# A change to a kernel

A Trainium2 kernel in raw Bass. Each change is traced through the code before it is run; then its result is given, and at the end why.

## The inputs

From the reference program:

~~~python
kernel_name = 'mk_adaln_d1_jaxref_r8_395dfc'
_drawn_inputs = setup_inputs
def setup_inputs(seed: int=0):
    np.random.seed(seed)
    _w = jnp.asarray
    def _L0_attn_setup():
        import jax, jax.numpy as jnp
        import numpy as np
        HEADS = 16
        KV_HEADS = 4
        DIM_HEAD = 64
        SCALE = DIM_HEAD ** (-0.5)
        def _rotate_half(x):
            x1, x2 = jnp.split(x, 2, axis=-1)
            return jnp.concatenate((-x2, x1), axis=-1)
        def _rope_freqs(n, d):
            inv_freq = 1.0 / 10000.0 ** (jnp.arange(0, d, 2, dtype=jnp.float32) / d)
            freqs = jnp.einsum('i,j->ij', jnp.arange(n, dtype=jnp.float32), inv_freq)
            return jnp.concatenate((freqs, freqs), axis=-1)
        key = jax.random.key(seed)
        ks = jax.random.split(key, 4)
        b, n, dim = (2, 256, 128)
        inner = HEADS * DIM_HEAD
        s = dim ** (-0.5)
        return {'x': jax.random.normal(ks[0], (b, n, dim), jnp.float32), 'Wq': jax.random.normal(ks[1], (dim, inner), jnp.float32) * s, 'Wkv': jax.random.normal(ks[2], (dim, DIM_HEAD * KV_HEADS * 2), jnp.float32) * s, 'Wo': jax.random.normal(ks[3], (inner, dim), jnp.float32) * s, 'bo': jnp.zeros((dim,), jnp.float32)}
    _L0_attn_in = _L0_attn_setup()
    def _L0_ffn_setup():
        import jax, jax.numpy as jnp
        import numpy as np
        def _binarize(w):
            alpha = jax.lax.stop_gradient(jnp.mean(jnp.abs(w), axis=1, keepdims=True))
            bw = alpha * jnp.sign(w)
            return w + jax.lax.stop_gradient(bw - w)
        key = jax.random.key(seed)
        k1, k2, k3, k4, k5 = jax.random.split(key, 5)
        D, H = (128, 512)
        x = jax.random.normal(k1, (64, 196, D), dtype=jnp.float32)
        w1 = jax.random.normal(k2, (H, D), dtype=jnp.float32) * 0.02
        b1 = jax.random.normal(k3, (H,), dtype=jnp.float32) * 0.02
        w2 = jax.random.normal(k4, (D, H), dtype=jnp.float32) * 0.02
        b2 = jax.random.normal(k5, (D,), dtype=jnp.float32) * 0.02
        return {'x': x, 'w1': w1, 'b1': b1, 'w2': w2, 'b2': b2}
    _L0_ffn_in = _L0_ffn_setup()
    _L0_c = _w((lambda *s: np.random.randn(*s).astype(np.float32) * 0.05)(16, 128))
    _L0_wmod = _w((lambda *s: np.random.randn(*s).astype(np.float32) * 0.05)(128, 6 * 128) * 128 ** (-0.5))
    _d = {'L0_attn_x': _L0_attn_in['x'], 'L0_attn_Wq': _L0_attn_in['Wq'], 'L0_attn_Wkv': _L0_attn_in['Wkv'], 'L0_attn_Wo': _L0_attn_in['Wo'], 'L0_attn_bo': _L0_attn_in['bo'], 'L0_ffn_w1': _L0_ffn_in['w1'], 'L0_ffn_b1': _L0_ffn_in['b1'], 'L0_ffn_w2': _L0_ffn_in['w2'], 'L0_ffn_b2': _L0_ffn_in['b2'], 'L0_c': _L0_c, 'L0_wmod': _L0_wmod}
    _x0 = _d['L0_attn_x']
    _d['L0_attn_x'] = jax.random.normal(jax.random.fold_in(jax.random.key(seed), 1), (16, 256, 128), dtype=_x0.dtype)
    del _x0
    return _d
def setup_inputs(seed=0):
    import zlib
    import numpy as np
    out = dict(_drawn_inputs(seed))
    spreads = {'L0_attn_bo': (0.0, 0.325)}
    factors = {'L0_ffn_w1': 6.708, 'L0_ffn_b1': 8.0, 'L0_ffn_w2': 6.502, 'L0_ffn_b2': 8.0}
    for name, (base, spread) in spreads.items():
        noise = np.random.default_rng([zlib.crc32(name.encode()), seed]).standard_normal(out[name].shape)
        drawn = base * np.exp(spread * noise) if base else spread * noise
        out[name] = jnp.asarray(drawn.astype(out[name].dtype))
    for name, factor in factors.items():
        out[name] = (out[name] * factor).astype(out[name].dtype)
    return out
~~~

## The kernel

This version passes the check below. Parts that the changes do not touch are left out, as marked.

~~~python
from contextlib import ExitStack
import numpy as np
import concourse.bass as bass
from concourse import mybir
F32 = mybir.dt.float32
F32R = mybir.dt.float32r
ALU = mybir.AluOpType
ACT = mybir.ActivationFunctionType
AX = mybir.AxisListType
P = 128
B, N, D = 16, 256, 128
C = N // P
HEADS, KV, DH = 16, 4, 64
GROUP = HEADS // KV
INNER = HEADS * DH
PAIRS = HEADS // 2
QK = HEADS + KV
WIDE = (HEADS + 2 * KV) * DH
FF = 512
# ... lines 20 to 36 stand in the diff
QKV_ORDER = [(0, 2), (1, 2), (0, 0), (1, 0), (0, 1), (1, 1)]
def unit_banks():
    banks, turn = [], 0
    for _, u in ALL_UNITS:
        if u == ("yT", 1):
            banks.append(first_half)
            assert turn - first_turn < 4
            continue
        if u == ("yT", 0):
            first_half, first_turn = turn % 4, turn
        banks.append(turn % 4)
        turn += 1
    return banks
UNIT_BANK = unit_banks()
TAIL_BANK = {u: (u[1] % 2 if u[0] == "bc" else int(u[0] == "zT")) for u in OUT_UNITS}
# ... lines 52 to 58 stand in the diff
        self.number = 2 * t + odd if isinstance(t, int) else None
    def __getattr__(self, name):
        return self.holds.get(name, False)
    def count(self, per, more, batch=0):
        return self.t * (2 * per) + (per * (self.odd + batch) + more)
    def batch(self, ahead):
        return self.t * 2 + (self.odd + ahead)
    def par(self, ahead):
        return (self.odd + ahead) % 2
def attention_steps(eng, body):
    body(Step(-1, 1, prep=True, norm=True))
    body(Step(0, 0, attn=True, prep=True, norm=True))
    with eng.Fori(0, B // 2 - 2) as t:
        body(Step(t, 1, attn=True, prep=True, out=True, norm=True))
        body(Step(t, 2, attn=True, prep=True, out=True, norm=True))
    body(Step(B // 2 - 2, 1, attn=True, prep=True, out=True, norm=True))
    body(Step(B // 2 - 2, 2, attn=True, prep=True, out=True, norm=True))
    body(Step(B // 2 - 1, 1, attn=True, out=True))
    body(Step(B // 2, 0, out=True, tail=True))
def mlp_steps(eng, body, first=False):
# ... lines 79 to 81 left out
    if first:
# ... lines 83 to 92 left out
        mlp_step(n // 2, n % 2)
def has(st, u):
    return st.out if u in OUT_UNITS else st.attn if u in LATE_UNITS else st.prep
def ahead(u):
# ... lines 97 to 111 stand in the diff
    return [u[1:] for _, u in units(st, s if end else s - 1) if u[0] == "qkv"]
def nth_unit(st, place):
    mine = sum(has(st, u) for _, u in ALL_UNITS[:place + 1])
    every, late, out = len(ALL_UNITS), len(LATE_UNITS), len(OUT_UNITS)
    first = every - out - late
    if st.number == -1:
        return mine
    if st.number == 0:
        return first + mine
    if st.tail:
        return first + (every - out) + (B - 2) * every + late + out + mine
    return st.count(every, first + (every - out) - every + mine)
def bank(st, place):
    return TAIL_BANK[ALL_UNITS[place][1]] if st.tail else UNIT_BANK[place]
def last_in_bank(st, place):
    for k in range(place - 1, -1, -1):
        if has(st, ALL_UNITS[k][1]) and bank(st, k) == bank(st, place):
            return ALL_UNITS[k][1], 0
    if st.number == -1:
        return None
    before = Step(0, 0, prep=not st.tail, attn=st.number != 0, out=st.number != 0)
    for k in range(len(ALL_UNITS) - 1, -1, -1):
        if UNIT_BANK[k] == bank(st, place) and has(before, ALL_UNITS[k][1]):
            assert st.tail or ALL_UNITS[k][1] not in OUT_UNITS
            return ALL_UNITS[k][1], 1
def adaln_layer(nc, x, wq, wkv, wo, bo, w1, b1, w2, b2, c, wmod, cos, sin, out):
    ctx = ExitStack()
    with ctx:
        def sb(name, shape, dt=F32):
            return ctx.enter_context(nc.sbuf_tensor(name, shape, dt))
        def sem(name):
            return ctx.enter_context(nc.semaphore(name))
        ident = sb("ident", [P, P])
        ident_r = sb("ident_r", [P, P], F32R)
        minus_half = sb("minus_half", [P, C])
        xa = sb("xa", [P, B, C, D])
        w_all = sb("w_all", [P, WIDE])
        w_hi = sb("w_hi", [P, WIDE], F32R)
        w_lo = sb("w_lo", [P, WIDE], F32R)
        wo_sb = sb("wo_sb", [P, PAIRS, D])
        cos_sb = sb("cos_sb", [P, C, DH])
        sin_sb = sb("sin_sb", [P, C, DH])
        w1_sb = sb("w1_sb", [P, KF, D])
        w2_sb = sb("w2_sb", [P, FF])
        alpha1 = sb("alpha1", [P, KF])
        alpha2 = sb("alpha2", [P, 1])
        b1_sb = sb("b1_sb", [P, KF])
        b2_sb = sb("b2_sb", [P, 1])
        bo_sb = sb("bo_sb", [P, 1])
# ... lines 161 to 167 stand in the diff
        ga_bo = sb("ga_bo", [P, B])
        gb_alpha = sb("gb_alpha", [P, B])
        gb_b2 = sb("gb_b2", [P, B])
        stats = sb("stats", [P, C, 6])
        pause = sb("pause", [P, 1])
        mean_var = sb("mean_var", [P, C, 2])
        var_eps = sb("var_eps", [P, C])
        rstd = sb("rstd", [P, C])
        xn = sb("xn", [P, C, D])
        h_t = sb("h_t", [P, N])
        h_hi = [sb(f"h_hi{i}", [P, N], F32R) for i in range(2)]
        h_lo = [sb(f"h_lo{i}", [P, N], F32R) for i in range(2)]
        rot_a = [sb(f"rot_a{i}", [P, 8, DH]) for i in range(2)]
        rot_b = [sb(f"rot_b{i}", [P, 8, DH]) for i in range(2)]
        rot_sum = [sb(f"rot_sum{i}", [P, 8, DH]) for i in range(2)]
        qk_rot = sb("qk_rot", [P, C, QK, 2, DH], F32R)
        v_hi = [sb(f"v_hi{i}", [P, C, KV, DH + 1], F32R) for i in range(2)]
        v_lo = [sb(f"v_lo{i}", [P, C, KV, DH + 1], F32R) for i in range(2)]
        k_hi2 = [sb(f"k_hi2{i}", [P, KV, N], F32R) for i in range(2)]
# ... lines 187 to 192 stand in the diff
        probs_lo = [sb(f"probs_lo{i}", [P, C, 2, N], F32R) for i in range(2)]
        o_un = sb("o_un", [DH + 1, PAIRS, 2, N])
        sums = sb("sums", [P, 16])
        recip = sb("recip", [P, 16])
        recip_hi = sb("recip_hi", [P, 16], F32R)
        recip_lo = sb("recip_lo", [P, 16], F32R)
        recip_parts = [sb(f"recip_parts{i}", [P, N], F32R) for i in range(2)]
        select = sb("select", [P, PAIRS, DH], F32R)
        o_t = sb("o_t", [P, PAIRS, N])
        z_sb = sb("z_sb", [P, N])
        s1t = sb("s1t", [P, KF, P], F32R)
        sign1 = probs[0][:, 0, :, :].rearrange("p h (k d) -> p (h k) d", k=2)
        sign2 = probs[0][:, 1, :, :].rearrange("p h i -> p (h i)")
        s2t = w_all[:, 0:FF].rearrange("p (k f) -> p k f", k=KF)
# ... lines 207 to 213 stand in the diff
        score_ps, o_ps, unit_ps = banks("score_ps", 2), banks("o_ps", 2), banks("unit_ps", 4)
        mlp_xt_ps, mlp_zt_ps, ff1_ps = score_ps[0], score_ps[1], [unit_ps[2:4], unit_ps[0:2]]
        x0_in, x_in, wq_in, wo_in, rope_in = sem("x0_in"), sem("x_in"), sem("wq_in"), sem("wo_in"), sem("rope_in")
        c_in, wmod_in, ffw_in, bias_in = sem("c_in"), sem("wmod_in"), sem("ffw_in"), sem("bias_in")
        consts_ready, ident_zero, ident_ready = sem("consts_ready"), sem("ident_zero"), sem("ident_ready")
        w_hi_ready, w_lo_ready = sem("w_hi_ready"), sem("w_lo_ready")
# ... lines 220 to 224 left out
        unit_full = sem("unit_full")
        ln_stats, ln_aggr, ln_var, ln_rstd, ln_out = (
            sem("ln_stats"), sem("ln_aggr"), sem("ln_var"), sem("ln_rstd"), sem("ln_out"))
# ... lines 228 to 233 left out
        neg_max_zero, max_ready, max_t_ready = sem("neg_max_zero"), sem("max_ready"), sem("max_t_ready")
# ... lines 235 to 240 left out
        z_ready, x2_ready = sem("z_ready"), sem("x2_ready")
# ... lines 242 to 246 left out
            sem("s2r_ready"), sem("g_hi_ready"), sem("pool_g_lo_ready"), sem("dve_g_lo_ready"))
        y_out = [sem(f"y_out{i}") for i in range(2)]
        block = ctx.enter_context(nc.Block())
        @block.sync
# ... lines 251 to 257 stand in the diff
            sp.dma_start(sin_sb[:, :, :], sin.rearrange("(c p) d -> p c d", p=P)).then_inc(rope_in, 16)
            sp.dma_start(bo_sb[:, :], bo.rearrange("(p o) -> p o", o=1)).then_inc(bias_in, 16)
            sp.dma_start(b2_sb[:, :], b2.rearrange("(p o) -> p o", o=1)).then_inc(bias_in, 16)
            for k in range(KF):
                sp.dma_start(b1_sb[:, k:k + 1], b1[k * P:(k + 1) * P].rearrange("(p o) -> p o", o=1)).then_inc(bias_in, 16)
            sp.dma_start(w1_sb[:, :, :], w1.rearrange("(k p) d -> p k d", p=P)).then_inc(ffw_in, 16)
            sp.dma_start(w2_sb[:, :], w2).then_inc(ffw_in, 16)
            for b in range(1, B, 5):
                sp.dma_start(xa[:, b:b + 5, :, :], x[b:b + 5].rearrange("b (c p) d -> p b c d", p=P)).then_inc(x_in, 16)
            sp.dma_start(wo_sb[:, :, :], wo.rearrange("(s p) n -> p s n", p=P)).then_inc(wo_in, 16)
            def high_parts(st, quarter, batch):
                sp.wait_ge(q_ready, st.count(8, 2 * quarter + 2, batch))
                sp.dma_start(q_him[quarter % 2][0:DH, :, :].bitcast(F32),
                             q_hilo[st.par(batch)][0:DH, 4 * quarter:4 * quarter + 4, :].bitcast(F32)).then_inc(q_him_in[quarter], 16)
            def maxima(st, quarter, batch):
                sp.wait_ge(max_t_ready, st.count(4, quarter + 1, batch))
                sp.dma_start(q_him[quarter % 2][DH:DH + 1, :, :].bitcast(F32).rearrange("o h (c i) -> o (h c) i", c=C),
                             neg_max_t[quarter % 2][:, :].bitcast(F32)).then_inc(q_him_in[quarter], 16)
            def gather_sums(st, half, batch):
                sp.wait_ge(o_un_ready, st.count(8, 4 * half + 4, batch))
                sp.dma_start(sums[:, :], o_un[DH:DH + 1, 4 * half:4 * half + 4, :, :]
                             .rearrange("o s h (b t) -> o (s h b) t", t=16)).then_inc(sums_in[half], 16)
            def spread_reciprocals(st, half, batch):
                sp.wait_ge(recip_lo_ready, st.count(2, half + 1, batch))
                for first, part in ((0, recip_hi), (32, recip_lo)):
                    sp.dma_start(recip_parts[half][first:first + PAIRS, :].bitcast(F32).rearrange("h (b t) -> h b t", t=16),
                                 part[:, :].bitcast(F32)).then_inc(recip_in[half], 16)
            def step(st):
                if st.attn:
# ... lines 287 to 304 left out
            with sp.Fori(0, B // 2) as t:
                for odd in range(2):
                    sp.wait_ge(y_ready, t * 2 + (odd + 1))
                    sp.dma_start(out[bass.ds(t * 2 + odd, 1)].rearrange("b (c p) d -> p (b c) d", p=P),
                                 y_sb[odd][:, :, :]).then_inc(y_out[odd], 16)
            for odd in range(2):
                sp.wait_ge(y_out[odd], 16 * (B // 2))
        @block.gpsimd
        def _(pool):
            pool.memset(ident[:, :], 0.0).then_inc(ident_zero, 1)
# ... lines 315 to 318 left out
            for i in range(2):
                pool.memset(v_hi[i][:, :, :, DH:DH + 1].bitcast(F32), 1.0)
                pool.memset(v_lo[i][:, :, :, DH:DH + 1].bitcast(F32), 0.0).then_inc(consts_ready, 1)
# ... lines 322 to 338 left out
            def step(st):
                for s in range(PAIRS):
                    if st.norm and s == STATISTICS_AT + 1:
                        rsqrt(st.count(1, 1, 2))
                    for place, w in slot_order(st, s):
                        if w == ("scores", 1):
                            for jc in range(2 if s in ON_POOL else 1):
                                pool.wait_ge(probs_ready, st.count(16, 2 * s + jc + 1))
# ... lines 347 to 362 left out
            def mlp_step(st):
                if st.norm and st.number != -2:
                    rsqrt(st.count(1, B + 1, 2))
                if st.ff2:
                    pool.wait_ge(g_hi_ready, st.count(1, 1, -1))
                    pool.tensor_tensor(g_lo[st.par(-1)][:, 0:3, :], g_sb[st.par(-1)][:, 0:3, :],
                                       g_hi[st.par(-1)][:, 0:3, :].bitcast(F32), ALU.subtract).then_inc(pool_g_lo_ready, 1)
# ... lines 370 to 372 left out
        def _(act):
# ... lines 374 to 376 left out
            act.activation(w_hi[:, :], w_all[:, :], ACT.Copy).then_inc(w_hi_ready, 1)
            act.wait_ge(c_t_ps, 1)
            act.activation(c_t[:, :], o_ps[0][:, 0:B], ACT.Copy).then_inc(c_t_ready, 1)
            act.wait_ge(mod_shifts, 1)
            act.wait_ge(ident_ready, 1)
            act.activation(ident_r[:, :], ident[:, :], ACT.Copy).then_inc(ident_r_ready, 1)
            def unit(st, place, u):
                kind, ps, par = u[0], unit_ps[bank(st, place)], st.par(ahead(u))
                if kind in ("s", "zT", "bc") or (kind == "qkv" and u[2] != 2) or u == ("yT", 0):
                    return
                act.wait_ge(unit_full, nth_unit(st, place))
                if kind == "xT":
                    b = st.batch(1)
                    act.activation(h_t[:, :], ps[:, 0:N], ACT.Identity, scale=mod[:, 1, bass.ds(b, 1)],
                                   bias=mod[:, 0, bass.ds(b, 1)]).then_inc(h_ready, 1)
                    act.wait_ge(h_ready, st.count(1, 1, 1))
                    act.activation(h_hi[0][:, :], h_t[:, :], ACT.Copy).then_inc(h_hi_ready, 1)
                if kind == "qkv":
                    act.activation(v_hi[par][:, u[1], :, 0:DH],
                                   ps[:, 256:512].rearrange("p (g d) -> p g d", g=KV), ACT.Copy).then_inc(v_hi_ready, 1)
                if kind == "kt":
                    high = ps[0:DH, :].rearrange("p (g i) -> p g i", g=2)
                    for half in range(2):
                        act.activation(k_hi2[par][half * DH:half * DH + DH, 2 * u[1]:2 * u[1] + 2, :], high,
                                       ACT.Copy).then_inc(k_hi_ready, 1)
                    act.activation(k_lo1[par][0:DH, 2 * u[1]:2 * u[1] + 2, :],
                                   ps[DH:P, :].rearrange("p (g i) -> p g i", g=2), ACT.Copy).then_inc(k_lo_ready, 1)
                if kind == "qt":
                    act.activation(q_hilo[par][:, 2 * u[1]:2 * u[1] + 2, :],
                                   ps[:, :].rearrange("p (h i) -> p h i", h=2), ACT.Copy).then_inc(q_ready, 1)
                if kind == "mT":
                    quarter = u[1]
                    if st.number != (-1, 0, None, None)[quarter]:
                        act.wait_ge(q_him_in[(quarter - 2) % 4], st.count(32, -32 if quarter < 2 else 0, ahead(u) + 1))
                    act.activation(neg_max_t[quarter % 2][:, :], ps[0:4 * C, 0:P], ACT.Copy).then_inc(max_t_ready, 1)
                if kind == "yT":
                    b = st.batch(-1)
                    act.activation(z_sb[:, :], ps[:, 0:N], ACT.Identity, scale=mod[:, 2, bass.ds(b, 1)],
                                   bias=ga_bo[:, bass.ds(b, 1)]).then_inc(z_ready, 1)
# ... lines 416 to 420 left out
            def signs():
                for half in range(2):
                    act.activation(select[32 * half:32 * half + 32, :, :],
                                   ident[0:32, 0:PAIRS].unsqueeze(2).broadcast_to([32, PAIRS, DH]), ACT.Copy).then_inc(select_ready, 1)
# ... lines 425 to 431 left out
            def mlp_step(st):
# ... lines 433 to 443 left out
                if st.store:
                    b, par = st.batch(-2), st.par(0)
# ... lines 446 to 453 left out
            def step(st):
                for s in range(PAIRS):
                    for place, w in slot_order(st, s):
                        if place is not None:
                            unit(st, place, w)
                        elif w[0] == "scores":
                            jc = w[1]
                            act.wait_ge(scores_full, st.count(16, 2 * s + jc + 1))
                            act.activation(probs[s % 2][:, jc, :, :].rearrange("p h i -> p (h i)"),
                                           score_ps[jc][:, :], ACT.Exp, scale=SCALE)
                            act.activation(probs_hi[s % 2][:, jc, :, :].rearrange("p h i -> p (h i)"),
                                           score_ps[jc][:, :], ACT.Exp, scale=SCALE).then_inc(probs_ready, 1)
# ... lines 466 to 481 left out
        def _(dve):
            def row(b, ch):
                return xa[:, bass.ds(b, 1), ch, :].rearrange("p b d -> p (b d)")
            def statistics(done, b):
                for ch in range(C):
                    ins = dve.bn_stats(stats[:, ch, :], row(b, ch))
                ins.then_inc(ln_stats, 1)
                dve.wait_ge(ln_stats, done)
                dve.memset(pause[:, :], 0.0)
                for ch in range(C):
                    ins = dve.bn_aggr(mean_var[:, ch, :], stats[:, ch, :])
                ins.then_inc(ln_aggr, 1)
                dve.wait_ge(ln_aggr, done)
                dve.tensor_scalar(var_eps[:, :], mean_var[:, :, 1], EPS, None, ALU.add).then_inc(ln_var, 1)
            def normalise_tokens(done, b):
                dve.wait_ge(ln_rstd, done)
                for ch in range(C):
                    ins = dve.tensor_scalar(xn[:, ch, :], row(b, ch), mean_var[:, ch, 0:1], rstd[:, ch:ch + 1],
                                            ALU.subtract, ALU.mult)
                ins.then_inc(ln_out, 1)
            dve.memset(select[64:P, :, :].bitcast(F32), 0.0).then_inc(select_ready, 1)
            for i in range(2):
                dve.memset(recip_parts[i][:, :].bitcast(F32), 0.0)
                dve.memset(k_lo1[i][DH:DH + 1, :, :].bitcast(F32), 1.0).then_inc(consts_ready, 1)
# ... lines 506 to 509 left out
            dve.wait_ge(silu_steps, 1)
            dve.reciprocal(c_silu[:, :], c_silu[:, :]).then_inc(silu_steps, 1)
            dve.wait_ge(silu_steps, 2)
            dve.tensor_tensor(c_silu[:, :], c_sb[:, :], c_silu[:, :], ALU.mult).then_inc(silu_ready, 1)
# ... lines 514 to 521 stand in the diff
            for k in (1, 4):
                ins = dve.tensor_scalar(mod[:, k, :], mod[:, k, :], 1.0, None, ALU.add)
            ins.then_inc(mod_shifts, 1)
            def unit(st, place, u):
                kind, ps, par = u[0], unit_ps[bank(st, place)], st.par(ahead(u))
                if kind in ("kt", "qt", "mT", "yT"):
                    return
                dve.wait_ge(unit_full, nth_unit(st, place))
                if kind == "xT":
                    dve.wait_ge(h_hi_ready, st.count(1, 1, 1))
                    dve.tensor_tensor(h_lo[0][:, :], h_t[:, :], h_hi[0][:, :].bitcast(F32), ALU.subtract).then_inc(h_lo_ready, 1)
                if kind == "qkv":
                    ch, n = u[1:]
                    k, heads = QKV_ORDER.index((ch, n)), 4 if n == 2 else 8
                    if n == 2:
                        dve.wait_ge(v_hi_ready, st.count(2, ch + 1, 1))
                        dve.tensor_tensor(v_lo[par][:, ch, :, 0:DH], ps[:, 256:512].rearrange("p (g d) -> p g d", g=KV),
                                          v_hi[par][:, ch, :, 0:DH].bitcast(F32), ALU.subtract)
                    if st.number != -1 or k >= 2:
                        dve.wait_ge(rot_summed, st.count(6, k - 1, 1))
                    raw = ps[:, 0:heads * DH].rearrange("p (h d) -> p h d", h=heads)
                    halves = ps[:, 0:heads * DH].rearrange("p (h t d) -> p h t d", h=heads, t=2)
                    dve.tensor_tensor(rot_a[k % 2][:, 0:heads, :], raw,
                                      cos_sb[:, ch:ch + 1, :].broadcast_to([P, heads, DH]), ALU.mult)
                    dve.tensor_tensor(rot_b[k % 2][:, 0:heads, :].rearrange("p h (t d) -> p h t d", t=2),
                                      halves[:, :, ::-1, :],
                                      sin_sb[:, ch:ch + 1, :].broadcast_to([P, heads, DH])
                                      .rearrange("p h (t d) -> p h t d", t=2), ALU.mult).then_inc(rot_parts, 1)
                if kind == "s":
# ... lines 551 to 557 stand in the diff
                        ins = dve.tensor_tensor(o_t[h * DH:h * DH + DH, u[1], :], o_un[0:DH, u[1], h, :],
                                                ps[h * DH:h * DH + DH, 0:N], ALU.mult)
                    ins.then_inc(o_t_ready, 1)
                if kind == "zT":
                    b = st.batch(-1)
                    dve.tensor_tensor(xa[:, bass.ds(b, 1), :, :].rearrange("p b c d -> p (b c) d"),
                                      ps[:, 0:N].rearrange("p (c d) -> p c d", c=C),
                                      xa[:, bass.ds(b, 1), :, :].rearrange("p b c d -> p (b c) d"),
                                      ALU.add).then_inc(x2_ready, 1)
# ... lines 567 to 574 left out
            def gates():
                dve.wait_ge(bias_in, 16 * (2 + KF))
                for n, k in enumerate((2, 5)):
# ... lines 578 to 588 left out
            def alphas():
                dve.wait_ge(ffw_in, 32)
                dve.tensor_reduce(alpha1[:, :], w1_sb[:, :, :], AX.X, ALU.add, apply_absolute_value=True)
                dve.tensor_reduce(alpha2[:, :], w2_sb[:, :], AX.X, ALU.add, apply_absolute_value=True).then_inc(alpha_raw, 1)
                dve.wait_ge(alpha_raw, 1)
                dve.tensor_scalar(alpha1[:, :], alpha1[:, :], 1.0 / D, None, ALU.mult)
                dve.tensor_scalar(gb_alpha[:, :], mod[:, 5, :], alpha2[:, 0:1], 1.0 / FF, ALU.mult, ALU.mult).then_inc(alpha_ready, 1)
            def mlp_step(st):
                if st.norm and st.number != -2:
                    statistics(st.count(1, B + 1, 2), st.batch(2))
                if st.ff2:
                    dve.wait_ge(gelu_done, st.count(KF, 0))
                    dve.tensor_copy(g_hi[st.par(-1)][:, :, :], g_sb[st.par(-1)][:, :, :]).then_inc(g_hi_ready, 1)
                if st.mod:
                    dve.wait_ge(mlp_h_ready, st.count(1, 1, 1))
                    dve.tensor_copy(h_hi[st.par(1)][:, :], h_t[:, :]).then_inc(mlp_h_hi_ready, 1)
# ... lines 605 to 610 left out
                if st.ff2:
                    dve.wait_ge(g_hi_ready, st.count(1, 1, -1))
                    dve.tensor_tensor(g_lo[st.par(-1)][:, 3, :], g_sb[st.par(-1)][:, 3, :],
                                      g_hi[st.par(-1)][:, 3, :].bitcast(F32), ALU.subtract).then_inc(dve_g_lo_ready, 1)
                if st.store:
                    b, par = st.batch(-2), st.par(0)
                    dve.wait_ge(mlp_zt_full, st.count(1, 1, -2))
                    if st.number not in (2, 3):
                        dve.wait_ge(y_out[par], st.t * 16 + -16)
# ... lines 620 to 622 left out
            def step(st):
                for s in range(PAIRS):
# ... lines 625 to 637 left out
                    if st.attn and s not in ON_POOL:
                        dve.wait_ge(probs_ready, st.count(16, 2 * s + 2))
                        dve.tensor_tensor(probs_lo[s % 2][:, 1, :, :], probs[s % 2][:, 1, :, :],
                                          probs_hi[s % 2][:, 1, :, :].bitcast(F32), ALU.subtract).then_inc(dve_lo_ready, 1)
# ... lines 642 to 650 left out
        def _(pe):
            pe.wait_ge(ident_ready, 1)
            pe.wait_ge(silu_ready, 1)
            pe.transpose(o_ps[0][:, 0:B], c_silu[:, :], ident[0:B, 0:B]).then_inc(c_t_ps, 1)
            pe.wait_ge(c_t_ready, 1)
            pe.wait_ge(wmod_in, 16)
            for k in range(6):
                ins = pe.matmul(o_ps[1][:, k * B:(k + 1) * B], wmod_sb[:, k * D:(k + 1) * D], c_t[:, :], start=True, stop=True)
            ins.then_inc(mod_ps, 1)
            def wait_for_reader(st, u, back):
                kind, of = u[0], ahead(u) - back
                if kind == "xT":
                    pe.wait_ge(h_ready, st.count(1, 1, of))
                if kind == "qkv":
                    pe.wait_ge(rot_parts, st.count(6, QKV_ORDER.index(u[1:]) + 1, of))
                if kind == "kt":
                    pe.wait_ge(k_lo_ready, st.count(2, u[1] + 1, of))
                if kind == "qt":
# ... lines 669 to 671 left out
                if kind == "mT":
                    pe.wait_ge(max_t_ready, st.count(4, u[1] + 1, of))
                if kind == "bc":
                    pe.wait_ge(o_t_ready, st.count(8, u[1] + 1, of))
                if kind == "yT":
# ... lines 677 to 691 stand in the diff
                        pe.wait_ge(h_lo_ready, st.count(1, 1, 1))
                        if st.number == -1:
                            pe.wait_ge(w_lo_ready, 1)
                    own, cols = slice(ch * P, (ch + 1) * P), slice(n * 512, (n + 1) * 512)
                    pe.matmul(ps[:, :], h_hi[0][:, own], w_hi[:, cols], start=True, stop=False)
                    pe.matmul(ps[:, :], h_hi[0][:, own], w_lo[:, cols], start=False, stop=False)
# ... lines 698 to 716 stand in the diff
                        pe.wait_ge(q_ready, st.count(8, h // 2 + 1, ahead(u)))
                    if h % 8 == 0:
                        pe.wait_ge(k_hi_ready, st.count(4, h // 4 + 2, ahead(u)))
                    for ch in range(C):
                        ins = pe.matmul(ps[:, ch * N:(ch + 1) * N], q_hilo[par][:, h, ch * P:(ch + 1) * P],
# ... lines 722 to 728 stand in the diff
                        pe.wait_ge(recip_in[half], st.count(32, 32, ahead(u)))
                    ins = pe.matmul(ps[:, 0:N], select[:, 2 * (u[1] % 4):2 * (u[1] % 4) + 2, :].rearrange("k h d -> k (h d)"),
                                    recip_parts[half][:, :], start=True, stop=True)
                if kind == "yT":
                    pe.wait_ge(o_t_ready, st.count(8, 0))
                    own = slice(u[1] * P, (u[1] + 1) * P)
                    for s in range(PAIRS):
# ... lines 736 to 745 stand in the diff
                    pe.wait_ge(k_lo_ready, st.count(2, s // 4 + 1))
                if s % 2 == 0 and jc == 0:
                    pe.wait_ge(q_him_in[s // 2], st.count(32, 32))
                if st.number != 0 or s > 0:
                    pe.wait_ge(probs_ready, st.count(16, k - 1))
                js, hs, ps = slice(jc * P, (jc + 1) * P), slice(2 * s, 2 * s + 2), score_ps[jc]
                pe.matmul(ps[:, :], k_hi2[par][:, g, js],
                          q_hilo[par][:, hs, :].rearrange("p h i -> p (h i)"), start=True, stop=False)
                pe.matmul(ps[:, :], k_lo1[par][:, g, js],
                          q_him[s // 2 % 2][:, s % 2 * 2:s % 2 * 2 + 2, :].rearrange("p h i -> p (h i)"),
                          start=False, stop=True).then_inc(scores_full, 1)
            def product_with_v(st, s, part):
                pair, par = (s - 1) % 8, st.par(0 if s >= 1 else -1)
                i, g = pair % 2, 2 * pair // GROUP
                if part == 0:
# ... lines 761 to 780 stand in the diff
                for k in range(KF):
                    pe.transpose(score_ps[0][:, k * P:(k + 1) * P], sign1[:, k, :], ident[:, :])
                for k in range(KF):
                    ins = pe.transpose(score_ps[1][:, k * P:(k + 1) * P], sign2[:, k * P:(k + 1) * P], ident[:, :])
                ins.then_inc(sign_ps, 1)
            def mlp_step(st):
                if st.number == -2:
                    pe.wait_ge(probs_ready, 2 * B * PAIRS)
                if st.number == 0:
# ... lines 790 to 794 left out
                if st.number == 1:
                    pe.wait_ge(x2_ready, B)
                    pe.wait_ge(o_un_ready, B * PAIRS)
                if st.ff1:
                    pe.wait_ge(mlp_h_lo_ready, st.count(1, 1))
                    if st.number not in (0, 1):
                        pe.wait_ge(gelu_done, st.count(KF, 0, -1))
                    for k in range(KF):
                        into = ff1_ps[st.par(0)][k // 2][:, (k % 2) * N:(k % 2) * N + N]
                        pe.matmul(into, s1t[:, k, :], h_hi[st.par(0)][:, :], start=True, stop=False)
                        ins = pe.matmul(into, s1t[:, k, :], h_lo[st.par(0)][:, :], start=False, stop=True)
                    ins.then_inc(ff1_done, 1)
                if st.store:
                    pe.wait_ge(mlp_z_ready, st.count(1, 1, -2))
                    if st.number != 2:
                        pe.wait_ge(y_ready, st.count(1, 0, -2))
                    for ch in range(C):
                        ins = pe.transpose(mlp_zt_ps[:, ch * P:(ch + 1) * P], z_sb[:, ch * P:(ch + 1) * P], ident[:, :])
                    ins.then_inc(mlp_zt_full, 1)
                if st.norm:
                    pe.wait_ge(ln_out, st.count(1, B + 1, 2))
                    if st.number != -2:
                        pe.wait_ge(mlp_h_ready, st.count(1, 0, 2))
                    for ch in range(C):
                        ins = pe.transpose(mlp_xt_ps[:, ch * P:(ch + 1) * P], xn[:, ch, :], ident[:, :])
                    ins.then_inc(mlp_xt_full, 1)
                if st.ff2:
                    if st.number == 1:
                        pe.wait_ge(s2r_ready, 1)
                    if st.number not in (1, 2):
                        pe.wait_ge(mlp_z_ready, st.count(1, 0, -2))
                    for part, g in enumerate((g_hi, g_lo)):
                        if part == 0:
# ... lines 828 to 831 left out
                        for k in range(KF):
                            ins = pe.matmul(o_ps[st.par(-1)][:, 0:N], s2r[:, k, :], g[st.par(-1)][:, k, :],
                                            start=(part, k) == (0, 0), stop=(part, k) == (1, KF - 1))
                    ins.then_inc(ff2_done, 1)
            def step(st):
                if st.number == 0:
                    pe.wait_ge(consts_ready, 5)
                    pe.wait_ge(select_ready, 3)
# ... lines 840 to 848 stand in the diff
                            product_with_v(st, s, w[1])
                    if st.number == -1 and s == SIGNS_AT:
                        signs()
                    if st.tail and s == 1:
                        mlp_steps(pe, mlp_step, first=True)
# ... lines 854 to 857 left out
def rotary_tables():
    inv_freq = (1.0 / 10000.0 ** (np.arange(0, DH, 2, dtype=np.float32) / np.float32(DH))).astype(np.float32)
    freqs = np.arange(N, dtype=np.float32)[:, None] * inv_freq[None, :]
    cos, sin = np.cos(freqs), np.sin(freqs)
    return (np.concatenate([cos, cos], 1).astype(np.float32), np.concatenate([-sin, sin], 1).astype(np.float32))
def kernel(**inputs):
# ... lines 864 to 870 left out
    out = nc.dram_tensor("out_x", (B, N, D), F32, kind="ExternalOutput").ap()
# ... lines 872 to 874 left out
~~~

## The check

Each version is built for the chip and then run in the instruction-level simulator with its race detector on. The run must end, and the outputs must be finite and agree with the reference within bounds. A version can fail by a data race, a semaphore race, a deadlock, NaN or inf, wrong values, a read of memory that it has not written, or a refusal by the build. The simulator fills memory that was never written with NaN and refuses most reads of bytes that still belong to an earlier tile.

## Change 1, to the kernel above

~~~diff
--- before.py
+++ after.py
@@ -20,17 +20,36 @@
 KF = FF // P
 SCALE = DH ** -0.5
 EPS = 1e-5
-UNITS = [
-    [("s", 4), ("s", 5), ("s", 6), ("s", 7), ("xT", 0), ("qt", 4), ("mT", 1)],
-    [("qkv", 0, 2), ("s", 8), ("qkv", 1, 2), ("qt", 5), ("s", 9)],
-    [("s", 10), ("s", 11), ("qkv", 0, 0), ("qt", 6), ("mT", 2)],
-    [("s", 12), ("qkv", 1, 0), ("bc", 4), ("bc", 5), ("kt", 0), ("qt", 7)],
-    [("bc", 6), ("bc", 7), ("s", 13), ("s", 14), ("s", 15), ("yT", 0), ("mT", 3)],
-    [("yT", 1), ("kt", 1), ("qkv", 0, 1), ("qt", 0), ("qt", 1)],
-    [("s", 0), ("s", 1), ("s", 2), ("s", 3), ("qkv", 1, 1), ("mT", 0), ("zT", 0)],
-    [("bc", 0), ("bc", 1), ("bc", 2), ("qt", 2), ("qt", 3), ("bc", 3)],
+SLOTS = [
+    "S0 s4 S1 s5 m s6 m s7 m xT0 m xT0 m qt4 m qt4 qt4 qt4 mT1",
+    "S0 qkv02 S1 m qt5 m qt5 m qt5 m qt5 m s8 m qkv12 s9",
+    "S0 s10 S1 s11 m qt6 m qt6 m qt6 m qt6 m qkv00 m mT2",
+    "S0 bc4 S1 bc5 m qt7 m qt7 m qt7 m qt7 m s12 m qkv10",
+    "S0 bc6 S1 bc7 m s13 m kt0 m kt0 m kt0 m kt0 m s14 s15 yT0 mT3",
+    "S0 S1 yT1 m qt0 m qt0 m qt0 m qt0 m qt1 m qt1 qt1 qt1 qkv01",
+    "S0 s0 S1 s1 m s2 m s3 m kt1 m kt1 m kt1 m kt1 qkv11 zT0 zT0 mT0",
+    "S0 bc0 S1 bc1 m qt2 m qt2 m qt2 m qt2 m qt3 m qt3 qt3 qt3 bc2 bc3",
 ]
-ALL_UNITS = [(slot, u) for slot, units in enumerate(UNITS) for u in units]
+def parsed(slots):
+    found = []
+    for text in slots:
+        words, slot, product = text.split(), [("un",)], 0
+        for n, word in enumerate(words):
+            kind = word.rstrip("0123456789")
+            number = word[len(kind):]
+            if kind == "S":
+                slot.append(("scores", int(number)))
+            elif kind == "m":
+                slot.append(("pv", product))
+                product += 1
+            else:
+                name = (kind, *map(int, number)) if kind == "qkv" else (kind, int(number))
+                slot.append(("part", name, words[:n].count(word), word not in words[n + 1:]))
+        found.append(slot)
+    return found
+ORDER = parsed(SLOTS)
+ALL_UNITS = [(slot, w[1]) for slot, order in enumerate(ORDER) for w in order if w[0] == "part" and w[3]]
+PLACE = {u: k for k, (_, u) in enumerate(ALL_UNITS)}
 LATE_UNITS = ([("qt", s) for s in range(4, PAIRS)] + [("s", h) for h in range(4, HEADS)] + [("mT", q) for q in range(1, 4)]
               + [("bc", s) for s in range(4)])
 OUT_UNITS = [("bc", s) for s in range(4, PAIRS)] + [("yT", 0), ("yT", 1), ("zT", 0)]
@@ -52,7 +71,6 @@
 STATISTICS_AT, NORMALISE_AT, RECIPROCALS_AT = 4, 6, (5, 2)
 SIGNS_AT = 4
 ON_POOL = (1, 3, 4, 5, 7)
-WORK = [("un",), ("scores", 0), ("scores", 1), ("pv", 0), ("pv", 1), ("pv", 2), ("pv", 3)]
 class Step:
     def __init__(self, t, odd, **holds):
         self.t, self.odd, self.holds = t, odd, holds
@@ -97,15 +115,12 @@
     return -1 if u in OUT_UNITS else 0 if u in LATE_UNITS else 1
 def units(st, slot):
     return [(k, u) for k, (s, u) in enumerate(ALL_UNITS) if s == slot and has(st, u)]
+def slot_parts(st, s):
+    held = {"scores": st.attn, "pv": st.attn if s >= 1 else st.out, "un": st.attn if s >= 2 else st.out}
+    return [w for w in ORDER[s] if (has(st, w[1]) if w[0] == "part" else held[w[0]])]
 def slot_order(st, s):
-    held = {"scores": st.attn, "pv": st.attn if s >= 1 else st.out, "un": st.attn if s >= 2 else st.out}
-    rest, order = units(st, s), []
-    for w in WORK:
-        if held[w[0]]:
-            order.append((None, w))
-            if rest and w[0] in ("scores", "pv"):
-                order.append(rest.pop(0))
-    return order + rest
+    return [(PLACE[w[1]], w[1]) if w[0] == "part" else (None, w)
+            for w in slot_parts(st, s) if w[0] != "part" or w[3]]
 def rotated(st, s, end):
     if end == st.attn or (st.attn and s == 0):
         return []
@@ -161,7 +176,6 @@
         c_sb = sb("c_sb", [B, D])
         c_silu = sb("c_silu", [B, D])
         c_t = sb("c_t", [P, B])
-        wmod_sb = sb("wmod_sb", [P, 6 * D])
         mod = sb("mod", [P, 6, B])
         gate_sign = sb("gate_sign", [P, B])
         gate_abs = sb("gate_abs", [P, B])
@@ -187,6 +201,7 @@
         k_lo1 = [sb(f"k_lo1{i}", [DH + 1, KV, N], F32R) for i in range(2)]
         q_hilo = [sb(f"q_hilo{i}", [P, HEADS, N], F32R) for i in range(2)]
         q_him = [sb(f"q_him{i}", [DH + 1, 4, N], F32R) for i in range(2)]
+        neg_max = sb("neg_max", [P, 4, P], F32R)
         neg_max_t = [sb(f"neg_max_t{i}", [4 * C, P], F32R) for i in range(2)]
         probs = [sb(f"probs{i}", [P, C, 2, N]) for i in range(2)]
         probs_hi = [sb(f"probs_hi{i}", [P, C, 2, N], F32R) for i in range(2)]
@@ -207,7 +222,7 @@
         g_sb, g_hi, g_lo = ([part[i][:, :, :, :].rearrange("p c h i -> p (c h) i") for i in range(2)]
                             for part in (probs, probs_hi, probs_lo))
         s2r = q_hilo[0][:, 0:2, :].rearrange("p a (b d) -> p (a b) d", b=2)
-        neg_max = [w_all[:, 2 * FF + i * P:2 * FF + (i + 1) * P] for i in range(4)]
+        wmod_sb = probs[1][:, :, :, :].rearrange("p c h i -> p (c h i)")[:, 0:6 * D]
         y_sb = [w_all[:, FF + i * C * D:FF + (i + 1) * C * D].rearrange("p (c d) -> p c d", c=C) for i in range(2)]
         def banks(name, n):
             return [ctx.enter_context(nc.psum_tensor(f"{name}{i}", [P, 512], F32)) for i in range(n)]
@@ -251,7 +266,7 @@
         def _(sp):
             sp.dma_start(c_sb[:, :], c).then_inc(c_in, 16)
             sp.dma_start(xa[:, 0, :, :], x[0].rearrange("(c p) d -> p c d", p=P)).then_inc(x0_in, 16)
-            sp.dma_start(wmod_sb[:, :], wmod).then_inc(wmod_in, 16)
+            sp.dma_start(wmod_sb, wmod).then_inc(wmod_in, 16)
             sp.dma_start(w_all[:, 0:INNER], wq).then_inc(wq_in, 16)
             sp.dma_start(w_all[:, INNER:WIDE], wkv).then_inc(wq_in, 16)
             sp.dma_start(cos_sb[:, :, :], cos.rearrange("(c p) d -> p c d", p=P)).then_inc(rope_in, 16)
@@ -514,8 +529,7 @@
             normalise_tokens(1, 0)
             dve.wait_ge(w_hi_ready, 1)
             dve.tensor_tensor(w_lo[:, :], w_all[:, :], w_hi[:, :].bitcast(F32), ALU.subtract).then_inc(w_lo_ready, 1)
-            dve.wait_ge(w_lo_ready, 1)
-            dve.memset(w_all[:, 2 * FF:WIDE], 0.0).then_inc(neg_max_zero, 1)
+            dve.memset(neg_max[:, :, :].bitcast(F32), 0.0).then_inc(neg_max_zero, 1)
             dve.wait_ge(mod_ps, 1)
             dve.tensor_copy(mod[:, :, :], o_ps[1][:, 0:6 * B].rearrange("p (k b) -> p k b", k=6)).then_inc(mod_raw, 1)
             dve.wait_ge(mod_raw, 1)
@@ -551,7 +565,7 @@
                     if st.number == -1 and u[1] == 0:
                         dve.wait_ge(neg_max_zero, 1)
                     first = u[1] % 4 * C
-                    dve.tensor_reduce(neg_max[u[1] // 4][:, first:first + C], ps[:, :].rearrange("p (c j) -> p c j", c=C), AX.X,
+                    dve.tensor_reduce(neg_max[:, u[1] // 4, first:first + C], ps[:, :].rearrange("p (c j) -> p c j", c=C), AX.X,
                                       ALU.max, negate=True).then_inc(max_ready, 1)
                 if kind == "bc":
                     for h in range(2):
@@ -677,15 +691,15 @@
                     pe.wait_ge(z_ready, st.count(1, 1, of))
                 if kind == "zT":
                     pe.wait_ge(x2_ready, st.count(1, 1, of))
-            def unit(st, place, u):
+            def unit(st, place, u, part, last):
                 kind, ps, par = u[0], unit_ps[bank(st, place)], st.par(ahead(u))
                 before = last_in_bank(st, place)
-                if before and u != ("yT", 1):
+                if before and u != ("yT", 1) and part == 0:
                     wait_for_reader(st, *before)
                 if kind == "xT":
-                    pe.wait_ge(ln_out, st.count(1, 1, 1))
-                    for ch in range(C):
-                        ins = pe.transpose(ps[:, ch * P:(ch + 1) * P], xn[:, ch, :], ident[:, :])
+                    if part == 0:
+                        pe.wait_ge(ln_out, st.count(1, 1, 1))
+                    ins = pe.transpose(ps[:, part * P:(part + 1) * P], xn[:, part, :], ident[:, :])
                 if kind == "qkv":
                     ch, n = u[1:]
                     if (ch, n) == QKV_ORDER[0]:
@@ -698,19 +712,18 @@
                     ins = pe.matmul(ps[:, :], h_lo[0][:, own], w_hi[:, cols], start=False, stop=True)
                 if kind in ("kt", "qt"):
                     first = 2 * u[1] + (HEADS if kind == "kt" else 0)
-                    if (st.number, kind, u[1]) == (-1, "kt", 0):
+                    if (st.number, kind, u[1], part) == (-1, "kt", 0, 0):
                         pe.wait_ge(ident_r_ready, 1)
-                    if (kind, u[1]) == ("kt", 0):
+                    if (kind, u[1], part) == ("kt", 0, 0):
                         pe.wait_ge(rot_ready, st.count(6, 2, 1))
-                    if (kind, u[1]) == ("qt", 0):
+                    if (kind, u[1], part) == ("qt", 0, 0):
                         pe.wait_ge(rot_ready, st.count(6, 4, 1))
-                    if (kind, u[1]) == ("qt", 4):
+                    if (kind, u[1], part) == ("qt", 4, 0):
                         pe.wait_ge(rot_ready, st.count(6, 6))
-                    for h in range(2):
-                        for ch in range(C):
-                            ins = pe.matmul(ps[:, h * N + ch * P:h * N + (ch + 1) * P],
-                                            qk_rot[:, ch, first + h, :, :].rearrange("p t d -> p (t d)"),
-                                            ident_r[:, :], start=True, stop=True)
+                    h, ch = part // 2, part % 2
+                    ins = pe.matmul(ps[:, part * P:(part + 1) * P],
+                                    qk_rot[:, ch, first + h, :, :].rearrange("p t d -> p (t d)"),
+                                    ident_r[:, :], start=True, stop=True)
                 if kind == "s":
                     h, g = u[1], u[1] // GROUP
                     if h % 2 == 0:
@@ -722,7 +735,7 @@
                                         k_hi2[par][:, g, :], start=True, stop=True)
                 if kind == "mT":
                     pe.wait_ge(max_ready, st.count(16, 4 * (u[1] + 1), ahead(u)))
-                    ins = pe.transpose(ps[:, 0:P], neg_max[u[1]], ident[:, :])
+                    ins = pe.matmul(ps[:, 0:P], neg_max[:, u[1], :], ident_r[:, :], start=True, stop=True)
                 if kind == "bc":
                     half = u[1] // 4
                     if u[1] % 4 == 0:
@@ -736,10 +749,11 @@
                         ins = pe.matmul(ps[:, own], wo_sb[:, s, :], o_t[:, s, own],
                                         start=s == 0, stop=s == PAIRS - 1)
                 if kind == "zT":
-                    pe.wait_ge(z_ready, st.count(1, 1, -1))
-                    for ch in range(C):
-                        ins = pe.transpose(ps[:, ch * P:(ch + 1) * P], z_sb[:, ch * P:(ch + 1) * P], ident[:, :])
-                ins.then_inc(unit_full, 1)
+                    if part == 0:
+                        pe.wait_ge(z_ready, st.count(1, 1, -1))
+                    ins = pe.transpose(ps[:, part * P:(part + 1) * P], z_sb[:, part * P:(part + 1) * P], ident[:, :])
+                if last:
+                    ins.then_inc(unit_full, 1)
             def scores(st, s, jc):
                 par, g, k = st.par(0), 2 * s // GROUP, 2 * s + jc
                 if s % 4 == 0 and jc == 0:
@@ -761,20 +775,19 @@
                     pe.wait_ge(probs_ready, st.count(16, 2 * s))
                     if st.number != 0 or s >= 3:
                         pe.wait_ge(o_un_ready, st.count(8, s - 2))
-                if part >= 2:
+                if part >= 4:
                     on_pool, every = sum(q <= pair for q in ON_POOL), 8 + len(ON_POOL)
                     batch = 0 if s >= 1 else -1
-                    if part == 3 and pair not in ON_POOL:
+                    if part == 5 and pair not in ON_POOL:
                         pe.wait_ge(dve_lo_ready, st.count(16 - every, pair + 1 - on_pool, batch))
                     else:
-                        last_first = part == 2 and pair in ON_POOL
+                        last_first = part == 4 and pair in ON_POOL
                         pe.wait_ge(pool_lo_ready, st.count(every, pair + 1 + on_pool - last_first, batch))
-                p, v, chunks = [(probs_hi, v_hi, (0, 1)), (probs_hi, v_lo, (0, 1)),
-                                (probs_lo, v_hi, (0,)), (probs_lo, v_hi, (1,))][part]
-                for jc in chunks:
-                    ins = pe.matmul(o_ps[i][0:DH + 1, :], v[par][:, jc, g, :], p[i][:, jc, :, :].rearrange("p h i -> p (h i)"),
-                                    start=part == 0 and jc == 0, stop=part == 3)
-                if part == 3:
+                p, v = [(probs_hi, v_hi), (probs_hi, v_lo), (probs_lo, v_hi)][part // 2]
+                jc = part % 2
+                ins = pe.matmul(o_ps[i][0:DH + 1, :], v[par][:, jc, g, :], p[i][:, jc, :, :].rearrange("p h i -> p (h i)"),
+                                start=part == 0, stop=part == 5)
+                if part == 5:
                     ins.then_inc(pv_done, 1)
             def signs():
                 pe.wait_ge(signs_ready, 2)
@@ -840,9 +853,9 @@
                     pe.wait_ge(wo_in, 16)
                     pe.wait_ge(signs_t_ready, 2)
                 for s in range(PAIRS):
-                    for place, w in slot_order(st, s):
-                        if place is not None:
-                            unit(st, place, w)
+                    for w in slot_parts(st, s):
+                        if w[0] == "part":
+                            unit(st, PLACE[w[1]], *w[1:])
                         elif w[0] == "scores":
                             scores(st, s, w[1])
                         elif w[0] == "pv":
~~~

### Trace

**Step 1. Hunks.**
- `UNITS` becomes `SLOTS`/`parsed`, giving `ORDER`, `ALL_UNITS`, `PLACE`; this changes PE order, `UNIT_BANK` and `unit_full` counts. `kt` 0 moves from slot 3 to 4, `kt` 1 from 5 to 6.
- `WORK` goes; `slot_parts` is new and `slot_order` is derived from it.
- `wmod_sb` loses its buffer and becomes columns 0:768 of `probs[1]`.
- `neg_max` leaves `w_all` for its own [P,4,P] F32R buffer. Its memset loses the `w_lo_ready` wait; the reduce targets the new view.
- PE `unit` takes `part, last`; xT, kt, qt and zT are cut into single matmuls. `mT` becomes an F32R matmul with `ident_r`.
- `product_with_v` has six parts instead of four.
- The PE step loop walks `slot_parts`.

**Step 2. Parser.** "qkv02" gives kind `qkv`, digits (0,2); "s10" gives ("s",10); "m" and "S0" go to their own branches. `part` counts earlier equal words, and `last` is true on the final one. `w[1:]` is (name, part, last), matching `unit(st, place, u, part, last)`. The "m" words number 6 in each of the eight slots, so `pv` runs 0..5, and part 5 is always reached with its `pv_done`. Words per unit: xT 2, zT 2, each kt and qt 4, the rest 1. Names: 16 s, 8 qt, 8 bc, 6 qkv, 4 mT, 2 kt, 2 yT, xT, zT = 48, none lost.

**Step 3. Do parts of two units overlap?** Only "m" stands between equal words, so units finish in the order in which they start. `ALL_UNITS` sorted by last part is thus the PE order, and `nth_unit` remains right. With 48 units and 7 out units, step 1 starts at first + (48−7), as `st.count(every, first + (every - out) - every + mine)` gives.

**Step 4. Banks.** Turns equal places through mT3 (place 29). yT0 is place 28, bank 0; yT1 reuses bank 0 with turn − first_turn = 30 − 28 = 2, below 4. Then qt0 bank 2, qt1 3, qkv01 0, s0..s3 1,2,3,0, kt1 1, qkv11 2, zT 3, mT0 0, bc0 1, bc1 2, qt2 3, qt3 0, bc2 1, bc3 2. The last holders are qt3, bc2, bc3, qt2, none in `OUT_UNITS`, so the assertion holds. Seen from step 0, where the step before lacks late units, they are qt3, kt1, qkv11, qt2. `wait_for_reader` now runs at part 0 only. Could a reader still be in the bank at part 1? No: the wait precedes the first write, and no other unit enters between. Tail: bc4..bc7 use banks 0,1,0,1, yT bank 0, zT bank 1, each waiting at its first part.

**Step 5. Producers before consumers.** s8 needs q_ready 5: qt4 in slot 0. s10 needs qt5 (slot 1), s12 qt6 (slot 2), s14 qt7 (slot 3), s0 qt0 and s2 qt1 (slot 5), s4 and s6 the previous slot 7. s0 waits `k_hi_ready` 2, met by kt0 in slot 4; s8 waits 4, met by kt1 in slot 6 of the preceding step. kt0 needs rotations of qkv02 and qkv12 (slot 1); qt0 in slot 5 needs four, the last being qkv10 in slot 3; qt4 needs six, the last qkv11 in slot 6. Each mT follows its fourth s. yT0 follows bc7. No wait points forward in PE order.

**Step 6. Is the ACT wait in mT circular?** mT1 waits for `q_him_in[3]` of the preceding batch, which scores used in slot 6; mT2 for quarter 0 of this batch, used in slot 0; mT0 for quarter 2, used in slot 4. All are behind. bc4 now precedes S1 of slot 3; it needs the half-1 reciprocals, made at slot 2 from pair 7, whose products end in slot 0. The order of SP's step is left out; bc4 stood ahead of qt7 before too, and nothing printed makes that chain need S1.

**Step 7. Overwrites after kt moved.** kt1 now reads `qk_rot` heads 18 and 19 in slot 6. Their next write follows `unit_full` of qkv02/qkv12 in the next slot 1, later on PE. The Trainium skill's TensorE page states that matmuls start and complete in program order, so that completion covers kt1. `k_hi2` alternates by batch; its old readers end a step earlier. v parts: qkv02 stands after every product of slot 0, hence after pair 7 of the older batch. `o_un` pair 0 is rewritten in slot 2; bc2 and bc3 readers are awaited by s5 and s6 in slot 0 (banks 1, 2).

**Step 8. Six products.** Part//2 gives hi·hi, hi·lo, lo·hi; part%2 the chunk. `start` only at 0, `stop` only at 5. Pair 0: part 4 waits pool 1, part 5 DVE 1. Pair 1: part 4 waits pool 1+1+1−1 = 2, part 5 waits 3. Pair 7: on_pool 5, waits 12 and 13 of 13. The accumulator lies in `o_ps`, the interleaved units in `unit_ps`, so no zero region is shared.

**Step 9. `wmod_sb` on `probs[1]`.** The view has 1024 columns; 768 are used. Is there an early writer? The sign views are in `probs[0]`. The first printed write of `probs[1]` is the exp of slot 1 in step 0, after `scores_full`; PE waited on `wmod_in` and issued the six mod matmuls long before. Closed by `act.wait_ge(scores_full, ...)`.

**Step 10. `neg_max`.** Columns 8..127 must be zero, not NaN, because the identity matmul sums over partitions and the whole lhsT is read. The memset covers all 4×128 columns and `dve.wait_ge(neg_max_zero, 1)` precedes the first reduce; `max_ready` then carries both to PE. It no longer touches `w_all`, so the dropped `w_lo_ready` wait guards nothing. Quarter q is rewritten only after `unit_full` of a later s, which follows that quarter's mT. `ident_r` is awaited at kt0 of step −1, before mT0. Both matmul operands are F32R. Zeros written through `bitcast(F32)` are exact in F32R. The reduce is a max, not a sum, with a 4-byte output in SBUF; whether the builder objects to F32R there is not something the Trainium skill says. Rounding the maximum shifts one row's exponents alike and cancels in the division; `neg_max_t` was already F32R.

**Step 11. Space and hidden users.** +2048 B for `neg_max`, −3072 B for `wmod_sb`. `units` remains for `rotated`. Left-out lines may test `("pv", k)`; indices 0..3 still occur once per slot.

**Step 12. Weighing.** No fault was found. The riskiest new access is the wmod load into `probs[1]`, closed by the exp's `scores_full` wait behind the mod matmuls. Residual doubt lies in the F32R reduce output and SP's unseen order. The forecast is a pass.

Verdict before the run: it passes the check (chance of passing: 86 in 100).

### Result

The version passed the check. It also gave the right result on a Trainium2 chip.

## Why change 1 passed

A near version deadlocked:

~~~text
DeadlockException: Deadlock detected!
simulate(): machine quiescent with 10 timeline(s) still parked — deadlock:
  Core 0: ACT waits for PE, PE waits for ACT.
  The program has branches, so an instruction said to be still to come may never run.
  Core 0: ACT is stuck at I-5775 (FusedRegOps, just before kernel.py:429): unit_full (Sem128) is 91 and must be >= 92. PE I-3623 (Matmult, kernel.py:734) adds 1 on each pass of its loop, and PE is stuck in that loop at I-3960; 228 more instructions would add to it.
[cut]
~~~

From that version to this one:

~~~diff
--- before.py
+++ after.py
@@ -27,5 +27,5 @@
     "S0 bc4 S1 bc5 m qt7 m qt7 m qt7 m qt7 m s12 m qkv10",
     "S0 bc6 S1 bc7 m s13 m kt0 m kt0 m kt0 m kt0 m s14 s15 yT0 mT3",
-    "S0 qkv01 S1 m qt0 m qt0 m qt0 m qt0 m qt1 m yT1 qt1 qt1 qt1",
+    "S0 S1 yT1 m qt0 m qt0 m qt0 m qt0 m qt1 m qt1 qt1 qt1 qkv01",
     "S0 s0 S1 s1 m s2 m s3 m kt1 m kt1 m kt1 m kt1 qkv11 zT0 zT0 mT0",
     "S0 bc0 S1 bc1 m qt2 m qt2 m qt2 m qt2 m qt3 m qt3 qt3 qt3 bc2 bc3",
@@ -60,5 +60,5 @@
         if u == ("yT", 1):
             banks.append(first_half)
-            assert turn - first_turn <= 4
+            assert turn - first_turn < 4
             continue
         if u == ("yT", 0):
~~~

The tightest place is PSUM bank 0, shared by both `yT` parts. Splitting `qt` into separately placed matmuls lets another unit enter between its parts, while banks and reader waits go by the place of the last part.

The near slot `"... m qt1 m yT1 qt1 qt1 qt1"` does this. There `yT` 0 has turn 28, `qkv01` 30, `qt0` 31, and both `yT1` and `qt1` fall at turn 32, in bank 0. `assert turn - first_turn <= 4` admits the distance 4. By place `yT1` precedes `qt1`, so `last_in_bank` returns it. PE, at part 0 of `qt1`, then waits for `z_ready` from `yT1`, which stands later in its own stream. ACT makes `z_ready` only after `unit_full` of `yT1`.

The count fits the message: in step 1 the target is 18 + 41 + 33 = 92, and 91 is reached with `qt0`. The message gives ACT and PE waiting on each other; the `z_ready` wait follows from the code.

The passing order `"S0 S1 yT1 m qt0 ..."` issues `yT1` before any `qt` part. Its distance is 2, which `assert turn - first_turn < 4` accepts, and `qkv01` takes bank 0 only afterwards. The rule comes from the code.

The trace in hindsight. The forecast was right. Steps 3 and 4 decided it: only "m" stands between equal words, `yT1` is at distance 30 − 28 = 2, and the reader wait precedes a unit's first write. The banks, 48 units and semaphore targets recount correctly.

Step 4, "each waiting at its first part": `yT1` is excepted by `u != ("yT", 1)` and relies on `yT0`'s wait.

Step 10, "must be zero, not NaN, because the identity matmul sums over partitions": the sum stays within each lhsT column, so columns 8..127 reach only output partitions 8..127, and ACT reads `ps[0:4 * C, 0:P]`, partitions 0..7.

Steps 6 and 11 leaned partly on left-out lines. The pass settles the doubts about the F32R reduce output and SP's order for this build; the chip result was right too.

To carry over. When a unit is split into separately scheduled matmuls while bank choice and reader waits go by its last part, check at each first part that the unit named as the bank's previous holder has already been issued on that engine.
